# Prologue reordered: first head-maxima transpose ahead of the folded output bias on the shared misc bank, with the related PE and DVE waits moved

A Trainium2 kernel in raw Bass, reviewed for correctness before it was run.

## The reference

~~~python
import numpy as np
import jax
import jax.numpy as jnp
def _softmax(x, axis=-1):
    return jax.nn.softmax(x, axis=axis)
def _gelu(x):
    return jax.nn.gelu(x, approximate=True)
def _silu(x):
    return jax.nn.silu(x)
def _sigmoid(x):
    return jax.nn.sigmoid(x)
def _layernorm(x, axis=-1, eps=1e-05):
    m = jnp.mean(x, axis=axis, keepdims=True)
    v = jnp.var(x, axis=axis, keepdims=True)
    return (x - m) / jnp.sqrt(v + eps)
def _scatter_add(tgt, idx, src, axis=0):
    return tgt.at[idx].add(src)
def _segment_sum(src, seg, n):
    return jax.ops.segment_sum(src, seg, n)
kernel_name = 'mk_seq_preln_d1_jaxref_r8_c281ae'
def setup_inputs(seed: int=0):
    np.random.seed(seed)
    _w = jnp.asarray
    def _L0_attn_setup():
        import jax, jax.numpy as jnp
        import numpy as np
        N_EMBD = 128
        N_HEADS = 16
        HEAD_DIM = N_EMBD // N_HEADS
        NUM_BUCKETS = 32
        MAX_DISTANCE = 64
        def _relative_position_bucket(relative_position):
            rp = jnp.maximum(-relative_position, 0)
            max_exact = NUM_BUCKETS // 2
            is_small = rp < max_exact
            rp_f = jnp.maximum(rp, 1).astype(jnp.float32)
            large = max_exact + (jnp.log(rp_f / max_exact) / np.log(MAX_DISTANCE / max_exact) * (NUM_BUCKETS - max_exact)).astype(jnp.int32)
            large = jnp.minimum(large, NUM_BUCKETS - 1)
            return jnp.where(is_small, rp, large)
        key = jax.random.key(seed)
        ks = jax.random.split(key, 10)
        B, S = (2, 256)
        std = 1.0 / np.sqrt(N_EMBD)
        inp = {'hidden_states': jax.random.normal(ks[0], (B, S, N_EMBD), dtype=jnp.float32), 'Wq': jax.random.normal(ks[1], (N_EMBD, N_EMBD), dtype=jnp.float32) * std, 'bq': jnp.zeros((N_EMBD,), jnp.float32), 'Wk': jax.random.normal(ks[2], (N_EMBD, N_EMBD), dtype=jnp.float32) * std, 'bk': jnp.zeros((N_EMBD,), jnp.float32), 'Wv': jax.random.normal(ks[3], (N_EMBD, N_EMBD), dtype=jnp.float32) * std, 'bv': jnp.zeros((N_EMBD,), jnp.float32), 'Wo': jax.random.normal(ks[4], (N_EMBD, N_EMBD), dtype=jnp.float32) * std, 'bo': jnp.zeros((N_EMBD,), jnp.float32), 'rel_bias': jax.random.normal(ks[5], (NUM_BUCKETS, N_HEADS), dtype=jnp.float32) * 0.1}
        return inp
    _L0_attn_in = _L0_attn_setup()
    def _L0_ffn_setup():
        import jax, jax.numpy as jnp
        import numpy as np
        D_MODEL, D_FF, N_EXPERTS, TOP_K = (128, 512, 8, 2)
        B, S = (2, 256)
        key = jax.random.key(seed)
        ks = jax.random.split(key, 7)
        scale = 0.02
        return {'x': jax.random.normal(ks[0], (B, S, D_MODEL), dtype=jnp.float32), 'W1': jax.random.normal(ks[1], (N_EXPERTS, D_MODEL, D_FF), dtype=jnp.float32) * scale, 'b1': jnp.zeros((N_EXPERTS, D_FF), dtype=jnp.float32), 'W2': jax.random.normal(ks[2], (N_EXPERTS, D_FF, D_MODEL), dtype=jnp.float32) * scale, 'b2': jnp.zeros((N_EXPERTS, D_MODEL), dtype=jnp.float32), 'Wg': jax.random.normal(ks[3], (D_MODEL, N_EXPERTS), dtype=jnp.float32) * scale, 'bg': jnp.zeros((N_EXPERTS,), dtype=jnp.float32)}
    _L0_ffn_in = _L0_ffn_setup()
    _d = {'L0_attn_hidden_states': _L0_attn_in['hidden_states'], 'L0_attn_Wq': _L0_attn_in['Wq'], 'L0_attn_bq': _L0_attn_in['bq'], 'L0_attn_Wk': _L0_attn_in['Wk'], 'L0_attn_bk': _L0_attn_in['bk'], 'L0_attn_Wv': _L0_attn_in['Wv'], 'L0_attn_bv': _L0_attn_in['bv'], 'L0_attn_Wo': _L0_attn_in['Wo'], 'L0_attn_bo': _L0_attn_in['bo'], 'L0_attn_rel_bias': _L0_attn_in['rel_bias'], 'L0_ffn_W1': _L0_ffn_in['W1'], 'L0_ffn_b1': _L0_ffn_in['b1'], 'L0_ffn_W2': _L0_ffn_in['W2'], 'L0_ffn_b2': _L0_ffn_in['b2'], 'L0_ffn_Wg': _L0_ffn_in['Wg'], 'L0_ffn_bg': _L0_ffn_in['bg']}
    _x0 = _d['L0_attn_hidden_states']
    _d['L0_attn_hidden_states'] = jax.random.normal(jax.random.fold_in(jax.random.key(seed), 1), (16, 512, 128), dtype=_x0.dtype)
    del _x0
    return _d
def reference(L0_attn_hidden_states, L0_attn_Wq, L0_attn_bq, L0_attn_Wk, L0_attn_bk, L0_attn_Wv, L0_attn_bv, L0_attn_Wo, L0_attn_bo, L0_attn_rel_bias, L0_ffn_W1, L0_ffn_b1, L0_ffn_W2, L0_ffn_b2, L0_ffn_Wg, L0_ffn_bg):
    def _L0_attn_ref(hidden_states, Wq, bq, Wk, bk, Wv, bv, Wo, bo, rel_bias):
        import jax, jax.numpy as jnp
        import numpy as np
        N_EMBD = 128
        N_HEADS = 16
        HEAD_DIM = N_EMBD // N_HEADS
        NUM_BUCKETS = 32
        MAX_DISTANCE = 64
        def _relative_position_bucket(relative_position):
            rp = jnp.maximum(-relative_position, 0)
            max_exact = NUM_BUCKETS // 2
            is_small = rp < max_exact
            rp_f = jnp.maximum(rp, 1).astype(jnp.float32)
            large = max_exact + (jnp.log(rp_f / max_exact) / np.log(MAX_DISTANCE / max_exact) * (NUM_BUCKETS - max_exact)).astype(jnp.int32)
            large = jnp.minimum(large, NUM_BUCKETS - 1)
            return jnp.where(is_small, rp, large)
        B, S, _ = hidden_states.shape
        def shape(x):
            return x.reshape(B, S, N_HEADS, HEAD_DIM).transpose(0, 2, 1, 3)
        scale = 1.0 / np.sqrt(HEAD_DIM)
        q = shape(hidden_states @ Wq + bq)
        k = shape(hidden_states @ Wk + bk)
        v = shape(hidden_states @ Wv + bv)
        scores = jnp.einsum('bhqd,bhkd->bhqk', q * scale, k)
        ctx = jnp.arange(S)[:, None]
        mem = jnp.arange(S)[None, :]
        bucket = _relative_position_bucket(mem - ctx)
        position_bias = rel_bias[bucket].transpose(2, 0, 1)[None]
        scores = scores + position_bias * 8.0
        attn = jax.nn.softmax(scores.astype(jnp.float32), axis=-1).astype(scores.dtype)
        ctx_out = jnp.einsum('bhqk,bhkd->bhqd', attn, v)
        ctx_out = ctx_out.transpose(0, 2, 1, 3).reshape(B, S, N_EMBD)
        return ctx_out @ Wo + bo
    def _L0_ffn_ref(x, W1, b1, W2, b2, Wg, bg):
        import jax, jax.numpy as jnp
        import numpy as np
        D_MODEL, D_FF, N_EXPERTS, TOP_K = (128, 512, 8, 2)
        B, S = (2, 256)
        Bx, Sx, d = x.shape
        E = W1.shape[0]
        logits = jnp.einsum('bsd,de->bse', x, Wg) + bg
        topk_scores, topk_idx = jax.lax.top_k(logits, TOP_K)
        topk_scores = jax.nn.softmax(topk_scores, axis=-1)
        tokens = x.reshape(-1, d)
        idx_flat = topk_idx.reshape(-1, TOP_K)
        sc_flat = topk_scores.reshape(-1, TOP_K)
        comb = (jax.nn.one_hot(idx_flat, E, dtype=x.dtype) * sc_flat[..., None]).sum(axis=1)
        h = jnp.einsum('td,edf->etf', tokens, W1) + b1[:, None, :]
        even = (jnp.arange(E) % 2 == 0)[:, None, None]
        a = jnp.where(even, jax.nn.gelu(h, approximate=False), jax.nn.silu(h))
        y = jnp.einsum('etf,efd->etd', a, W2) + b2[:, None, :]
        out = jnp.einsum('te,etd->td', comb, y)
        return out.reshape(Bx, Sx, d)
    x = L0_attn_hidden_states
    x = x + _L0_attn_ref(_layernorm(x, axis=-1), L0_attn_Wq, L0_attn_bq, L0_attn_Wk, L0_attn_bk, L0_attn_Wv, L0_attn_bv, L0_attn_Wo, L0_attn_bo, L0_attn_rel_bias)
    x = x + _L0_ffn_ref(_layernorm(x, axis=-1), L0_ffn_W1, L0_ffn_b1, L0_ffn_W2, L0_ffn_b2, L0_ffn_Wg, L0_ffn_bg)
    return x
_drawn_inputs = setup_inputs
def setup_inputs(seed=0):
    import zlib
    import numpy as np
    out = dict(_drawn_inputs(seed))
    spreads = {'L0_attn_bq': (0.0, 0.571),
     'L0_attn_bk': (0.0, 0.8),
     'L0_attn_bv': (0.0, 0.1),
     'L0_attn_bo': (0.0, 0.1),
     'L0_ffn_b1': (0.0, 0.468),
     'L0_ffn_b2': (0.0, 0.1),
     'L0_ffn_bg': (0.0, 0.1)}
    factors = {}
    for name, (base, spread) in spreads.items():
        noise = np.random.default_rng([zlib.crc32(name.encode()), seed]).standard_normal(out[name].shape)
        drawn = base * np.exp(spread * noise) if base else spread * noise
        out[name] = jnp.asarray(drawn.astype(out[name].dtype))
    for name, factor in factors.items():
        out[name] = (out[name] * factor).astype(out[name].dtype)
    return out
~~~

## The kernel before

This version passed the check below.

Parts that the change does not touch are left out, as marked.

~~~python
from contextlib import ExitStack
import numpy as np
import concourse.bass as bass
from concourse import mybir
from concourse.alu_op_type import AluOpType as ALU
F32 = mybir.dt.float32
BF16 = mybir.dt.bfloat16
F16 = mybir.dt.float16
I32 = mybir.dt.int32
U32 = mybir.dt.uint32
ACT = mybir.ActivationFunctionType
AXX = mybir.AxisListType.X
P = 128
S = 512
D = 128
H = 16
HD = D // H
T = S // P
BUCKETS = 32
FAR = 59
HALF = 64
NPARTS = 3
STACK = NPARTS * NPARTS * HD
STEPS = (S // HALF - 1) * NPARTS
ROWS1 = STACK + STEPS
ROWS2 = ROWS1 + NPARTS
UH = 8
BW = 2 * HALF - 6
B1W = P + HALF
FWD = 192
BIAS_SCALE = 16.0
LOW_SCALE = 2048.0
LEAD = 12
EPS = 1e-5
RSQRT_SEED = 1597463007.0
NEWTON = 3
LN_STEPS = 4 + 4 * NEWTON
E = 8
TOPK = 2
DFF = 512
FT = DFF // P
TILE = 2 * P
TJ = TILE // P
ROW = D + 4
ID_COL, W_COL = D, D + 1
C_IDS = 0
C_IOTA8 = C_IDS + T
C_SIGN = C_IOTA8 + E
C_BASE = C_SIGN + E
C_PADID = C_BASE + E
C_IOTA = C_PADID + TJ
DEEP = 4
# ... lines 53 to 60 left out
def layer(nc, ctx, nb, io, out):
    sb = lambda name, shape, dt: ctx.enter_context(nc.sbuf_tensor(name, shape, dt))
    pb = lambda name, shape, dt: ctx.enter_context(nc.psum_tensor(name, shape, dt))
    sem = lambda name: ctx.enter_context(nc.semaphore(name))
    dram = lambda name, shape, dt: nc.dram_tensor(name, shape, dt, kind="Internal").ap()
# ... lines 66 to 104 left out
    stats, mv, ln_a, ln_y, ln_t = (
        [sb(f"{name}{n}", shape, F32) for n in range(2)]
        for name, shape in (("stats", [P, T, 6]), ("mv", [P, T, 2]), ("ln_a", [P, T]), ("ln_y", [P, T]), ("ln_t", [P, T])))
    negm = [sb(f"negm{n}", [P, UH * T], F32) for n in range(2)]
    mrest = sb("mrest", [UH * T, P], F32)
    mparts = [sb(f"mparts{n}", [UH * T, NPARTS, P], BF16) for n in range(2)]
    delta = sb("delta", [STEPS, H], F32)
    dparts = sb("dparts", [STEPS, NPARTS, H], BF16)
# ... lines 113 to 151 left out
    pvp = pb("pvp", [P, S], F32)
    misc = pb("misc", [P, S], F32)
    bias_scr = dram("bias_scr", (H, S), F32)
    q_scr = [dram(f"q_scr{n}", (NPARTS, NPARTS, P, S), BF16) for n in range(2)]
    k_scr = [dram(f"k_scr{n}", (NPARTS, P, S), BF16) for n in range(2)]
    ctx_scr = [dram(f"ctx_scr{n}", (4, P, S), F32) for n in range(2)]
    m_scr = [dram(f"m_scr{n}", (NPARTS, UH * T, P), BF16) for n in range(2)]
    disp = dram("disp", (E * region + TILE, ROW), F32)
    b_scr = dram("b_scr", (NPARTS, E * DFF + E * D), BF16)
# ... lines 161 to 166 left out
    at += H * B1W
    steprows = flat0[0:STEPS, at:at + UH * S // 2].bitcast(BF16).rearrange("p (h s) -> p h s", h=UH)
    at += UH * S // 2
    stepmask = flat0[0:STEPS, at:at + S + NPARTS]
    at += S + NPARTS
# ... lines 172 to 198 left out
    xgtp = [s1p[n][:, 0:TILE] for n in range(2)]
    yp = [pvp[:, 0:TJ * D].rearrange("p (j d) -> p j d", j=TJ), misc[:, 0:TJ * D].rearrange("p (j d) -> p j d", j=TJ)]
    bias_consts_in = sem("bias_consts_in")
    consts_in = sem("consts_in")
# ... lines 203 to 211 left out
    steps_set = sem("steps_set")
    steps_out = [sem(f"steps_out{n}") for n in range(2)]
    static_in = [sem(f"static_in{n}") for n in range(2)]
    late_consts_in = sem("late_consts_in")
    band_set = sem("band_set")
    bqs_set = sem("bqs_set")
# ... lines 218 to 220 left out
    xn_set = sem("xn_set")
    misc_full = sem("misc_full")
    misc_free = sem("misc_free")
    parts_chain = sem("parts_chain")
# ... lines 225 to 245 left out
    x2_out = sem("x2_out")
    ln2_chain = sem("ln2_chain")
    rows_set = sem("rows_set")
    gate_chain = sem("gate_chain")
    gate_diff = sem("gate_diff")
    gate_exp = sem("gate_exp")
    chosen_set = sem("chosen_set")
    slots_set = sem("slots_set")
    dispatched = sem("dispatched")
    bcol_in = sem("bcol_in")
    bcol_chain = sem("bcol_chain")
    bcol_set = sem("bcol_set")
    bcol_out = sem("bcol_out")
    brow_in = sem("brow_in")
    dummy_set = sem("dummy_set")
    base_set = sem("base_set")
    w_in = sem("w_in")
    table_chain = sem("table_chain")
    pads_set = sem("pads_set")
    padded = sem("padded")
    tables_set = sem("tables_set")
    xg_in = [sem(f"xg_in{n}") for n in range(DEEP)]
    meta_set = sem("meta_set")
    xgt_full = sem("xgt_full")
    xgt_set = sem("xgt_set")
    h_full = sem("h_full")
    functions_set = sem("functions_set")
    silu_set = sem("silu_set")
    acts_set = sem("acts_set")
    y_full = sem("y_full")
    y_set = sem("y_set")
    y_out = sem("y_out")
    w1_in = [sem(f"w1_in{n}") for n in range(DEEP)]
    rows_doubled = sem("rows_doubled")
    dummy_out = sem("dummy_out")
    dispatch_started = sem("dispatch_started")
    stats_seen = sem("stats_seen")
    logits_seen = sem("logits_seen")
    split_started = sem("split_started")
    add_started = sem("add_started")
    apply_started = sem("apply_started")
    load_started = sem("load_started")
    double_started = sem("double_started")
    LAST = nb - 1
    STORES = (NPARTS, 1)
    PROLOGUE = ["xt0", "q0", "k0", "v0", "xt1", "q1", "k1", "bias", "m0"]
    SLOT = ["gate", "rank", "m_mid", "v", "xt", "q", "k", "out", "m_end", "rowst"]
    TAIL = ["gate_a", "rank_a", "out", "rowst", "gate_b", "rank_b"]
    def slot_jobs(b):
        jobs = list(SLOT)
        if b == 0:
            jobs = [j for j in jobs if j not in ("out", "rowst")]
        if b < 2:
            jobs = [j for j in jobs if j not in ("gate", "rank")]
        if b + 2 > LAST:
            jobs = [j for j in jobs if j not in ("xt", "q", "k")]
        if b == LAST:
            jobs = [j for j in jobs if j not in ("v", "m_end")]
        return jobs
    def misc_count(seq, job):
        if not seq.known:
            return len(PROLOGUE) + len(slot_jobs(0)) + len(slot_jobs(1)) + len(SLOT) * (seq.b - 2) + SLOT.index(job) + 1
        before = len(PROLOGUE) + sum(len(slot_jobs(b)) for b in range(min(seq.b, nb)))
        return before + (TAIL if seq.b > LAST else slot_jobs(seq.b)).index(job) + 1
    def out_count(seq):
        return misc_count(seq.next(1), "out")
    def head_no(seq, h):
        return H * seq.b + h
    def slots(emit, eng):
        emit(Seq(0, 0))
        emit(Seq(0, 1))
        if nb > 4:
            with eng.Fori(1, nb // 2 - 1) as i:
                emit(Seq(i, 0))
                emit(Seq(i, 1))
        emit(Seq(nb // 2 - 1, 0))
        emit(Seq(nb // 2 - 1, 1))
    def ahead(seq, h):
        g = h + LEAD
        s = seq.next(g // H)
        return None if s.known and s.b > LAST else (s, g % H)
    def s1_banks(seq, h):
        own = [s1p[n][:] for n in range(2)]
        return own + [s2p[1][:, n, :] for n in range(2)] if seq.known and seq.b == 0 and h < LEAD else own
    def unit_buf(seq, h):
        return 2 * seq.p + h // UH
    turns = -(-ntiles // DEEP)
    def tile_loop(emit, eng):
        emit(0)
        with eng.Fori(1, turns - 1) as m:
            emit(m)
# ... lines 337 to 379 left out
    def experts_products(pe):
# ... lines 381 to 384 left out
        def transpose_rows(n, k, m):
            pe.wait_ge(xg_in[k], 16 * (m + 1))
            at_least(pe, xgt_set, n - 1, n - 2)
            for j in range(TJ):
                mm = nc.tensor.transpose(xgtp[k % 2][:, P * j:P * j + P], xg[k][:, j, 0:D], ident[:])
            mm.then_inc(xgt_full, 1)
        def hidden(n, k, m):
# ... lines 392 to 394 left out
            for f in range(FT):
                nc.tensor.matmul(hp[k % 2][:, f, :], w1t[k][:, P * f:P * f + P], xgt[k % 2], start=True, stop=False)
                mm = nc.tensor.matmul(hp[k % 2][:, f, :], b1t[k][:, P * f:P * f + P], ones3[:], start=False, stop=True)
            mm.then_inc(h_full, 1)
        def back(n, k):
# ... lines 400 to 402 left out
            for j in range(TJ):
                for f in range(FT):
                    nc.tensor.matmul(yp[k % 2][:, j, :], acts[k % 2][:, f, P * j:P * j + P], w2[:, bass.ds(off + P * f, D)],
                                     start=(f == 0), stop=False)
                mm = nc.tensor.matmul(yp[k % 2][:, j, :], ones3[:, 0:P], b2rows[:, bass.ds(off, D)], start=False, stop=True)
            mm.then_inc(y_full, 1)
        for n in range(2):
# ... lines 410 to 470 left out
    def ln1_apply(eng, seq):
        eng.wait_ge(ln_chain, LN_STEPS * seq.b + 2).then_inc(apply_started, 1)
        inverse_root(eng, 0, ln_chain, seq)
        if not (seq.known and seq.b == 0):
            before = seq.next(-1)
            count = 1 if before.known and before.b == 0 else (
                5 if before.known and before.b == 1 else misc_count(before.next(-2), "xt"))
            eng.wait_ge(misc_full, count).then_inc(apply_started, 1)
        for t in range(T):
            ins = eng.tensor_scalar(xn[:, t, :], xin[seq.p][:, t, :], mv[0][:, t, 0:1], ln_y[0][:, t:t + 1],
# ... lines 481 to 587 left out
    def _(sp):
# ... lines 589 to 594 left out
        def store_parts(seq):
            sp.wait_ge(qk_parts, 2 * seq.b + 1)
            for i in range(NPARTS):
                sp.dma_start(q_scr[seq.p][i].rearrange("j p s -> p j s"), qparts[:, i:i + 1, :].to_broadcast((P, NPARTS, S))).then_inc(qk_out[0], 16)
            sp.wait_ge(qk_parts, 2 * seq.b + 2)
            sp.dma_start(k_scr[seq.p].rearrange("i p s -> p i s"), kparts[:]).then_inc(qk_out[1], 16)
        def load_stack(seq, half):
            buf = 2 * seq.p + half
            if not (seq.known and seq.b < 2):
                sp.wait_ge(s2_full, 2 * (H * (seq.b - 2) + UH * (half + 1)))
            for k in range(2):
                sp.wait_ge(qk_out[k], 16 * STORES[k] * (seq.b + 1)).then_inc(load_started, 1)
# ... lines 607 to 627 left out
        sp.wait_ge(bias_out, 16)
        sp.dma_start(toep1, bass.AP(bias_scr.tensor, FWD, [[1, P], [S, H], [1, B1W]])).then_inc(toep_in, 16)
        for lo in (0, HALF):
            sp.dma_start(toep2[lo:lo + HALF], bass.AP(bias_scr.tensor, 0, [[1, HALF], [S, H], [1, BW]])).then_inc(toep_in, 16)
        for half in range(2):
            sp.wait_ge(steps_set, half + 1)
            for buf in (half, half + 2):
                sp.dma_start(qst[buf][STACK:ROWS1], steprows).then_inc(steps_out[half], 16)
            if half == 0:
                sp.dma_start(kst[0][STACK:ROWS2], static_rows).then_inc(static_in[0], 16)
                store_parts(Seq(0, 0))
                load_stack(Seq(0, 0), 0)
        for buf in range(1, 4):
            sp.dma_start(kst[buf][STACK:ROWS2], static_rows).then_inc(static_in[1], 16)
        load_stack(Seq(0, 0), 1)
        for dst, src in ((wg[:], io["wg"]), (order[:], io["order"]), (wo[:], io["wo"]),
                         (bg[:], io["bg"].rearrange("(o e) -> o e", o=1).to_broadcast((P, E))),
                         (bo[:], io["bo"].rearrange("(o d) -> o d", o=1).to_broadcast((P, D)))):
            sp.dma_start(dst, src).then_inc(late_consts_in, 16)
        sp.wait_ge(pads_set, 1)
        sp.dma_start(by_tile(disp[E * region:]), padrows[:]).then_inc(padded, 16)
# ... lines 649 to 681 left out
        def finish_ctx(seq):
# ... lines 683 to 690 left out
            sp.wait_ge(rden_out, 16 * (seq.b + 1))
            sp.dma_start(rdenb[:], rden_scr[seq.p].rearrange("(h o j) n -> h o (j n)", j=HD, o=1).to_broadcast((H, HD, S))).then_inc(norm_in, 16)
        def store_x2(seq):
            sp.wait_ge(misc_free, out_count(seq))
# ... lines 695 to 711 left out
        experts_loads(sp)
    @block.tensor
    def _(pe):
        filled = [0]
        def open_misc(count):
            if not (isinstance(count, int) and count == 1):
                pe.wait_ge(misc_free, count - 1)
        def job_xt(seq, count):
            open_misc(count)
            pe.wait_ge(xn_set, seq.b + 1)
            for t in range(T):
                mm = nc.tensor.transpose(misc[:, P * t:P * t + P], xn[:, t, :], ident[:])
            mm.then_inc(misc_full, 1)
        def job_project(seq, count, w, xt_count):
            open_misc(count)
            pe.wait_ge(misc_free, xt_count)
            nc.tensor.matmul(misc[:], w[:], xnt[seq.p][:], start=True, stop=True).then_inc(misc_full, 1)
        def job_v(seq, count):
            open_misc(count)
            for t in range(T):
                mm = nc.tensor.matmul(misc[:, D * t:D * t + D], xnt[seq.p][:, P * t:P * t + P], wv[:], start=True, stop=True)
            mm.then_inc(misc_full, 1)
        def job_m(seq, half, count):
            open_misc(count)
            pe.wait_ge(s1_free, 4 * (head_no(seq, UH * half) + UH))
            nc.tensor.transpose(misc[0:UH * T, 0:P], negm[half][:], ident[:]).then_inc(misc_full, 1)
        def job_out(seq, count):
            open_misc(count)
            pe.wait_ge(ctxt_set, seq.b + 1)
            for t in range(T):
                mm = nc.tensor.matmul(misc[:, D * t:D * t + D], ctxt[:, P * t:P * t + P], wo[:], start=True, stop=True)
            mm.then_inc(misc_full, 1)
        def job_rowst(seq, count):
            open_misc(count)
            pe.wait_ge(rows_set, seq.b + 1)
            for t in range(T):
                mm = nc.tensor.transpose(misc[:, P * t:P * t + P], rows[:, t, 0, 0:D], ident[:])
            mm.then_inc(misc_full, 1)
        def job_gate(seq, count):
            open_misc(count)
            for t in range(T):
                mm = nc.tensor.matmul(misc[:, E * t:E * t + E], rowst[:, P * t:P * t + P], wg[:], start=True, stop=True)
            mm.then_inc(misc_full, 1)
        def job_rank(seq, count):
            open_misc(count)
            pe.wait_ge(chosen_set, seq.b + 1)
            nc.tensor.matmul(misc[:, 0:(T + 1) * E], order[:, 0, :], chosenb[:].rearrange("p t e -> p (t e)"), start=True, stop=False)
            for d in range(1, T + 1):
                n = T + 1 - d
                mm = nc.tensor.matmul(misc[:, E * d:E * (T + 1)], order[:, 1, :], chosenb[:, 0:n, :], start=False, stop=(d == T))
            mm.then_inc(misc_full, 1)
        def max_scores(seq, h, tiles):
            buf, hh = unit_buf(seq, h), h % UH
            if h % UH == 0 and tiles[0] == 0:
                pe.wait_ge(stack_in[buf], (1 + NPARTS) * 16 * (seq.i + 1))
            for t in tiles:
                n = 4 * head_no(seq, h) + t
                banks = len(s1_banks(seq, h))
                if not (seq.known and n < banks):
                    pe.wait_ge(s1_free, n - banks + 1)
                lo = max(0, P * t - HALF)
                bank = s1_banks(seq, h)[t % banks]
                nc.tensor.matmul(bank, qst[buf][0:ROWS1, hh, P * t:P * t + P], kst[buf][0:ROWS1, hh, :],
                                 start=True, stop=False)
                nc.tensor.matmul(bank[:, lo:P * t + P], pick[:, 2, :], band1[:, h, lo - P * t + HALF:],
                                 start=False, stop=True).then_inc(s1_full, 1)
        def exp_scores(seq, h, pair):
            buf, hh = unit_buf(seq, h), h % UH
            n = 2 * head_no(seq, h) + pair
            if h % UH == 0 and pair == 0:
                pe.wait_ge(m_in[buf], 16 * (seq.i + 1))
            if not (seq.known and n < 2):
                pe.wait_ge(exp_done, n - 1)
            if seq.known and n == 1:
                pe.wait_ge(s1_free, 4 * LEAD)
            for j in range(2):
                t = 2 * pair + j
                out = s2p[pair][:, j, :]
                nc.tensor.matmul(out, kst[buf][:, hh, P * t:P * t + P], qst[buf][:, hh, :], start=True, stop=False)
                for g in range(2):
                    q0 = P * t + HALF * g
                    w = min(BW, S - q0)
                    mm = nc.tensor.matmul(out[:, q0:q0 + w], pick[:, g, :], band2[:, h, 0:w], start=False, stop=(g == 1))
            mm.then_inc(s2_full, 1)
        def weigh_values(seq, h):
            t, par = h % 4, (h // 4) % 2
            g = 4 * seq.b + h // 4
            if t == 0:
                pe.wait_ge(exp_done, 8 * (g + 1))
                if not (seq.known and g == 0):
                    pe.wait_ge(ctx_copied, g)
            for c in range(4):
                mm = nc.tensor.matmul(pvp[32 * c:32 * c + 32, :], vp[seq.p][:, t, 4 * (h // 4) + c, :],
                                      pt[par][:, c, t, :], start=(t == 0), stop=(t == T - 1))
            mm.then_inc(pv_done, 1)
        pe.wait_ge(bias_consts_in, 48)
        nc.tensor.matmul(s2p[0][0:H, 0, :], rel[:], onehot, start=True, stop=True).then_inc(bias_ps, 1)
        nc.tensor.matmul(s2p[1][0:STEPS, 0, 0:H], onehot[:, 0:1].to_broadcast((BUCKETS, STEPS)), rel[:], start=True, stop=True).then_inc(bias_ps, 1)
        pe.wait_ge(proj_in, 5 * 16)
        k = PROLOGUE.index("xt0") + 1
        job_xt(Seq(0, 0), k)
        job_project(Seq(0, 0), k + 1, wq, k)
        job_project(Seq(0, 0), k + 2, wk, k)
        pe.wait_ge(consts_in, 4 * 16)
        job_v(Seq(0, 0), k + 3)
        pe.wait_ge(static_in[0], 16)
        pe.wait_ge(steps_out[0], 32)
        pe.wait_ge(band1_set, 1)
        k = PROLOGUE.index("xt1") + 1
        for h in range(UH):
            max_scores(Seq(0, 0), h, range(T))
            if h == 0:
                job_xt(Seq(0, 1), k)
            if h == 1:
                job_project(Seq(0, 1), k + 1, wq, k)
            if h == 2:
                job_project(Seq(0, 1), k + 2, wk, k)
        pe.wait_ge(static_in[1], 48)
        pe.wait_ge(steps_out[1], 32)
        pe.wait_ge(late_consts_in, 5 * 16)
        open_misc(PROLOGUE.index("bias") + 1)
        nc.tensor.matmul(misc[:, 0:D], bv[:].to_broadcast((P, P)), wo[:], start=True, stop=True).then_inc(misc_full, 1)
        pe.wait_ge(band_set, 1)
        job_m(Seq(0, 0), 0, len(PROLOGUE))
        for h in range(UH, LEAD):
            max_scores(Seq(0, 0), h, range(T))
        def slot(seq):
            prev, nxt, inp = seq.next(-1), seq.next(1), seq.next(2)
            first = seq.known and seq.b == 0
            last = seq.known and seq.b == LAST
            inputs = not (seq.known and seq.b + 2 > LAST)
            for h in range(H):
                exp_scores(seq, h, 0)
                lead = ahead(seq, h)
                if lead:
                    max_scores(*lead, (0,))
                if h == 0 and not (seq.known and seq.b < 2):
                    job_gate(seq.next(-2), misc_count(seq, "gate"))
                if h == 2 and not (seq.known and seq.b < 2):
                    job_rank(seq.next(-2), misc_count(seq, "rank"))
                if h == 4:
                    job_m(seq, 1, misc_count(seq, "m_mid"))
                if h == 6 and not last:
                    job_v(nxt, misc_count(seq, "v"))
                if inputs:
                    if h == 8:
                        job_xt(inp, misc_count(seq, "xt"))
                    if h == 9:
                        job_project(inp, misc_count(seq, "q"), wq, misc_count(seq, "xt"))
                    if h == 10:
                        job_project(inp, misc_count(seq, "k"), wk, misc_count(seq, "xt"))
                if h == 12 and not last:
                    job_m(nxt, 0, misc_count(seq, "m_end"))
                if not first:
                    if h == 11:
                        job_out(prev, misc_count(seq, "out"))
                    if h == 15:
                        job_rowst(prev, misc_count(seq, "rowst"))
                behind = (seq, h - 4) if h >= 4 else (prev, h + 12)
                if lead:
                    max_scores(*lead, (1,))
                exp_scores(seq, h, 1)
                if lead:
                    max_scores(*lead, (2,))
                if h >= 4 or not first:
                    weigh_values(*behind)
                if lead:
                    max_scores(*lead, (3,))
        slots(slot, pe)
        end = Seq(LAST // 2, LAST % 2)
        for h in range(4):
# ... lines 883 to 891 left out
    def _(act):
        def copy_xt(seq, count):
            act.wait_ge(misc_full, count)
            nc.scalar.copy(xnt[seq.p][:], misc[:]).then_inc(misc_free, 1)
        def copy_q(seq, count):
            act.wait_ge(misc_full, count)
            if not (seq.known and seq.b == 0):
                act.wait_ge(qk_parts, 2 * seq.b - 1)
            nc.scalar.activation(q32[:], misc[:], ACT.Identity, bias=bqs[:], scale=HD ** -0.5).then_inc(misc_free, 1)
        def copy_k(seq, count):
            act.wait_ge(misc_full, count)
            if not (seq.known and seq.b == 0):
                act.wait_ge(qk_parts, 2 * seq.b)
            nc.scalar.activation(k32[:], misc[:], ACT.Identity, bias=bk[:], scale=1.0).then_inc(misc_free, 1)
        def copy_v(seq, count):
            act.wait_ge(misc_full, count)
            if seq.known and seq.b == 0:
                act.wait_ge(ones_set, 1)
            if not (seq.known and seq.b < 2):
                act.wait_ge(pv_done, 16 * (seq.b - 1))
            nc.scalar.copy(vp[seq.p][:, :, :, 0:HD], misc[:].rearrange("p (t h d) -> p t h d", t=T, h=H)).then_inc(misc_free, 1)
        def copy_rowst(seq, count):
            act.wait_ge(misc_full, count)
            nc.scalar.copy(rowst[:], misc[:]).then_inc(misc_free, 1)
        def gate_exponent(seq):
            act.wait_ge(gate_diff, seq.b + 1)
# ... lines 918 to 921 left out
        def load_maxima(seq, half):
            buf = 2 * seq.p + half
            act.wait_ge(m_out[half], 16 * (seq.b + 1))
            if not (seq.known and seq.b < 2):
                act.wait_ge(s2_full, 2 * (H * (seq.b - 2) + UH * (half + 1)))
            act.dma_start(qst[buf][ROWS1:ROWS2].rearrange("s h n -> s (h n)"),
                          m_scr[half].rearrange("s g n -> s (g n)")).then_inc(m_in[buf], 16)
# ... lines 929 to 939 left out
        for n in range(2):
            k = PROLOGUE.index(f"xt{n}") + 1
            copy_xt(Seq(0, n), k)
            copy_q(Seq(0, n), k + 1)
# ... lines 944 to 947 left out
        act.wait_ge(band_set, 1)
        act.wait_ge(steps_out[0], 32)
        act.wait_ge(steps_out[1], 32)
        act.wait_ge(bias_out, 16)
        store_maxima(Seq(0, 0), 0)
# ... lines 953 to 1001 left out
    def _(dve):
# ... lines 1003 to 1029 left out
        GATE_STEPS = 10
        def take_top(seq, count):
            link = chain_of(gate_chain, GATE_STEPS * seq.b)
            dve.wait_ge(misc_full, count)
            nc.vector.tensor_tensor(logits[:], misc[:, 0:T * E].rearrange("p (t e) -> p t e", t=T),
                                    bg[:].rearrange("p (o e) -> p o e", o=1).to_broadcast((P, T, E)), ALU.add).then_inc(misc_free, 1)
            dve.wait_ge(misc_free, count).then_inc(logits_seen, 1)
            for t in range(T):
# ... lines 1038 to 1040 left out
        def choose(seq):
# ... lines 1042 to 1046 left out
            link(nc.vector.tensor_tensor(
                chosen[:], choice[:].rearrange("p t (c o) -> p (t c) o", o=1).to_broadcast((P, T * TOPK, E)),
                numbers[:, C_IOTA8:C_IOTA8 + E].rearrange("p (o e) -> p o e", o=1).to_broadcast((P, T * TOPK, E)),
                ALU.is_equal))
            both = chosen[:].rearrange("p (t c) e -> p t c e", c=TOPK)
# ... lines 1052 to 1061 left out
        def place_rows(seq, count):
            n = GATE_STEPS * seq.b + 7
            def step(k, ins):
                ins.then_inc(gate_chain, 1)
                dve.wait_ge(gate_chain, n + k)
            dve.wait_ge(misc_full, count)
            step(1, nc.vector.tensor_tensor(place[:], misc[:, 0:T * E].rearrange("p (t e) -> p t e", t=T),
                                            counts[:].rearrange("p (o e) -> p o e", o=1).to_broadcast((P, T, E)), ALU.add))
            nc.vector.tensor_tensor(counts[:], counts[:], misc[:, T * E:(T + 1) * E], ALU.add).then_inc(misc_free, 1)
        def find_places(seq):
            n = GATE_STEPS * seq.b + 7
# ... lines 1073 to 1075 left out
            step(2, nc.vector.tensor_tensor(picked[:].rearrange("p (t c) e -> p t c e", c=TOPK), chosen[:].rearrange("p (t c) e -> p t c e", c=TOPK),
                                            place[:].rearrange("p t (o e) -> p t o e", o=1).to_broadcast((P, T, TOPK, E)), ALU.mult))
            step(3, nc.vector.tensor_reduce(slot_f[:], picked[:], AXX, ALU.add))
            if not (seq.known and seq.b == 0):
                dve.wait_ge(dispatched, 16 * TOPK * T * seq.b)
            nc.vector.tensor_copy(slot_i[:], slot_f[:]).then_inc(slots_set, 1)
        def split_m(seq, half, count):
            u = 2 * seq.b + half
            parts, src = mparts[half], misc[0:UH * T, 0:P]
            dve.wait_ge(misc_full, count)
            if not (seq.known and seq.b == 0):
                dve.wait_ge(m_out[half], 16 * seq.b)
# ... lines 1088 to 1090 left out
            dve.wait_ge(misc_free, count)
        def split_rest_of_m(seq, half):
            u = 2 * seq.b + half
            parts = mparts[half]
            nc.vector.tensor_copy(parts[:, 1, :], mrest[:]).then_inc(m_chain, 1)
            dve.wait_ge(m_chain, 2 * u + 2)
            nc.vector.tensor_tensor(parts[:, 2, :], mrest[:], parts[:, 1, :], ALU.subtract).then_inc(m_parts, 1)
        def take_maxima(seq, h, tiles=range(T)):
            half = h // UH
            for t in tiles:
                dve.wait_ge(s1_full, 4 * head_no(seq, h) + t + 1)
                nc.vector.tensor_reduce(negm[half][:, (h % UH) * T + t:(h % UH) * T + t + 1], s1_banks(seq, h)[t % len(s1_banks(seq, h))], AXX,
                                        ALU.max, negate=True).then_inc(s1_free, 1)
        def invert_sums(seq):
            dve.wait_ge(den_in, 16 * (seq.b + 1))
# ... lines 1106 to 1108 left out
        def add_residual(seq, count):
            dve.wait_ge(misc_full, count)
            dve.wait_ge(xres_set, seq.b + 1)
            if not (seq.known and seq.b == 0):
                dve.wait_ge(x2_out, 16 * seq.b)
                dve.wait_ge(rows_set, seq.b)
            nc.vector.tensor_tensor(x2[:].rearrange("p t d -> p (t d)"), misc[:], xres[:].rearrange("p t d -> p (t d)"),
                                    ALU.add).then_inc(misc_free, 1)
        chain = [0]
        def link(ins):
            chain[0] += 1
            ins.then_inc(bias_chain, 1)
            dve.wait_ge(bias_chain, chain[0])
        nc.vector.memset(token_base[:], 0.0)
        nc.vector.memset(chosenb[:], 0.0)
        nc.vector.memset(rows[:], 0.0)
        nc.vector.memset(padrows[:], 0.0).then_inc(dummy_set, 1)
        layernorm_rows(Seq(0, 0))
        dve.wait_ge(bias_ps, 2)
        dve.wait_ge(bias_consts_in, 48)
        link(nc.vector.tensor_copy(delta[:], s2p[1][0:STEPS, 0, 0:H]))
        link(nc.vector.tensor_copy(dparts[:, 0, :], delta[:]))
        link(nc.vector.tensor_tensor(drest[:], delta[:], dparts[:, 0, :], ALU.subtract))
        link(nc.vector.tensor_copy(dparts[:, 1, :], drest[:]))
        link(nc.vector.tensor_tensor(dparts[:, 2, :], drest[:], dparts[:, 1, :], ALU.subtract))
        link(nc.vector.tensor_scalar(dsel[:], dparts[:, 0, :], stepmask[:, S:S + 1], None, ALU.mult))
        for s in (1, 2):
            link(nc.vector.scalar_tensor_tensor(dsel[:], dparts[:, s, :], stepmask[:, S + s:S + s + 1], dsel[:], ALU.mult, ALU.add))
        for half in range(2):
            if half:
                k = PROLOGUE.index("q0") + 1
                split(dve, Seq(0, 0), 0, k, q32, qparts)
                split(dve, Seq(0, 0), 1, k + 1, k32, kparts)
                dve.wait_ge(steps_out[0], 32)
            for hh in range(UH):
                h = UH * half + hh
                ins = nc.vector.tensor_scalar(steprows[:, hh, :], stepmask[:, 0:S], dsel[:, h:h + 1], None, ALU.mult)
            ins.then_inc(steps_set, 1)
        dve.wait_ge(toep_in, 48)
        link(nc.vector.tensor_scalar(band1[:], toep1, 1.0 / BIAS_SCALE, None, ALU.mult))
        nc.vector.memset(band1[HALF:P, :, P:B1W], 0.0).then_inc(band1_set, 1)
        dve.wait_ge(consts_in, 4 * 16)
        nc.vector.tensor_copy(counts[:], numbers[:, C_BASE:C_BASE + E])
        dve.wait_ge(dummy_out, 16)
        nc.vector.tensor_copy(padrows[:, :, ID_COL], numbers[:, C_PADID:C_PADID + TJ]).then_inc(pads_set, 1)
        layernorm_rows(Seq(0, 1))
        for h in range(UH):
            take_maxima(Seq(0, 0), h)
        dve.wait_ge(late_consts_in, 5 * 16)
        dve.wait_ge(misc_full, PROLOGUE.index("bias") + 1)
        nc.vector.tensor_tensor(bo[:], bo[:], misc[:, 0:D], ALU.add).then_inc(bo_set, 1)
        dve.wait_ge(bo_set, 1).then_inc(misc_free, 1)
        for h in range(UH, LEAD):
            take_maxima(Seq(0, 0), h)
            if h == UH:
                split_m(Seq(0, 0), 0, len(PROLOGUE))
                split_rest_of_m(Seq(0, 0), 0)
        def slot(seq):
            prev, nxt, inp = seq.next(-1), seq.next(1), seq.next(2)
            first = seq.known and seq.b == 0
            last = seq.known and seq.b == LAST
            routed = not (seq.known and seq.b < 2)
            inputs = not (seq.known and seq.b + 2 > LAST)
            for h in range(H):
                lead = ahead(seq, h)
                if lead:
                    take_maxima(*lead, (0, 1))
                if h == 5:
                    split_rest_of_m(seq, 1)
                if h == 12 and not first:
                    ln2_collect(prev)
                if h == 13 and not last:
                    split_rest_of_m(nxt, 0)
                if routed:
                    if h == 1:
                        choose(seq.next(-2))
                    if h == 2:
                        weigh_choices(seq.next(-2))
                if inputs:
                    if h == 5:
                        ln1_measure(inp)
                if not first:
                    if h == 7:
                        invert_sums(prev)
                if lead:
                    take_maxima(*lead, (2,))
                if routed:
                    if h == 0:
                        take_top(seq.next(-2), misc_count(seq, "gate"))
                    if h == 2:
                        place_rows(seq.next(-2), misc_count(seq, "rank"))
                if h == 4:
                    split_m(seq, 1, misc_count(seq, "m_mid"))
                if not last:
                    if h == 12:
                        split_m(nxt, 0, misc_count(seq, "m_end"))
                if not first:
                    if h == 11:
                        add_residual(prev, misc_count(seq, "out"))
                if lead:
                    take_maxima(*lead, (3,))
                if h == 2 and routed:
                    find_places(seq.next(-2))
# ... lines 1212 to 1233 left out
    def _(pool):
# ... lines 1235 to 1237 left out
        def add_out_bias(seq):
            if seq.known and seq.b == 0:
                pool.wait_ge(bo_set, 1)
            pool.wait_ge(xres_in, 16 * (seq.b + 1))
            pool.tensor_tensor(xres[:], xres[:], bo[:].rearrange("p (o d) -> p o d", o=1).to_broadcast((P, T, D)),
                               ALU.add).then_inc(xres_set, 1)
        def double_rows(seq):
# ... lines 1245 to 1275 left out
        pool.wait_ge(band_set, 1)
        k = PROLOGUE.index("q1") + 1
        split(pool, Seq(0, 1), 0, k, q32, qparts)
        split(pool, Seq(0, 1), 1, k + 1, k32, kparts)
        split_biases()
        pool.wait_ge(late_consts_in, 5 * 16)
        def slot(seq):
            prev, nxt, inp = seq.next(-1), seq.next(1), seq.next(2)
# ... lines 1284 to 1352 left out
NAMES = {"x": "L0_attn_hidden_states", "wq": "L0_attn_Wq", "bq": "L0_attn_bq", "wk": "L0_attn_Wk", "bk": "L0_attn_bk",
# ... lines 1354 to 1360 left out
def kernel(**inputs):
# ... lines 1362 to 1369 left out
    io = {name: nc.dram_tensor(f"in_{name}", a.shape, mybir.dt.from_np(a.dtype), kind="ExternalInput").ap()
          for name, a in arrays.items()}
    out = nc.dram_tensor("out_rows", (nb * S + TILE, D), F32, kind="ExternalOutput").ap()
# ... lines 1373 to 1376 left out
~~~

## The change

The prologue should get the first eight heads' maxima to the split, store and reload path as early as possible. Therefore "m0" becomes job 8 on the `misc` PSUM bank and the folded bias product becomes job 9, issued just before the last leading head. PE's waits for the second half's static rows, the late constants and the second band move down to the places that first use them. DVE follows the same order: it splits the maxima right after head 7, takes heads 8 to 11, then adds the bias product into `bo`.

~~~diff
--- before.py
+++ after.py
@@ -287,9 +287,9 @@
     load_started = sem("load_started")
     double_started = sem("double_started")
     LAST = nb - 1
     STORES = (NPARTS, 1)
-    PROLOGUE = ["xt0", "q0", "k0", "v0", "xt1", "q1", "k1", "bias", "m0"]
+    PROLOGUE = ["xt0", "q0", "k0", "v0", "xt1", "q1", "k1", "m0", "bias"]
     SLOT = ["gate", "rank", "m_mid", "v", "xt", "q", "k", "out", "m_end", "rowst"]
     TAIL = ["gate_a", "rank_a", "out", "rowst", "gate_b", "rank_b"]
     def slot_jobs(b):
         jobs = list(SLOT)
@@ -825,17 +825,19 @@
             if h == 1:
                 job_project(Seq(0, 1), k + 1, wq, k)
             if h == 2:
                 job_project(Seq(0, 1), k + 2, wk, k)
-        pe.wait_ge(static_in[1], 48)
-        pe.wait_ge(steps_out[1], 32)
-        pe.wait_ge(late_consts_in, 5 * 16)
-        open_misc(PROLOGUE.index("bias") + 1)
-        nc.tensor.matmul(misc[:, 0:D], bv[:].to_broadcast((P, P)), wo[:], start=True, stop=True).then_inc(misc_full, 1)
+        job_m(Seq(0, 0), 0, PROLOGUE.index("m0") + 1)
+        for h in range(UH, LEAD):
+            if h == LEAD - 1:
+                pe.wait_ge(late_consts_in, 5 * 16)
+                open_misc(PROLOGUE.index("bias") + 1)
+                nc.tensor.matmul(misc[:, 0:D], bv[:].to_broadcast((P, P)), wo[:], start=True, stop=True).then_inc(misc_full, 1)
+            if h == UH:
+                pe.wait_ge(static_in[1], 48)
+                pe.wait_ge(steps_out[1], 32)
+            max_scores(Seq(0, 0), h, range(T))
         pe.wait_ge(band_set, 1)
-        job_m(Seq(0, 0), 0, len(PROLOGUE))
-        for h in range(UH, LEAD):
-            max_scores(Seq(0, 0), h, range(T))
         def slot(seq):
             prev, nxt, inp = seq.next(-1), seq.next(1), seq.next(2)
             first = seq.known and seq.b == 0
             last = seq.known and seq.b == LAST
@@ -1153,17 +1155,16 @@
         nc.vector.tensor_copy(padrows[:, :, ID_COL], numbers[:, C_PADID:C_PADID + TJ]).then_inc(pads_set, 1)
         layernorm_rows(Seq(0, 1))
         for h in range(UH):
             take_maxima(Seq(0, 0), h)
+        split_m(Seq(0, 0), 0, PROLOGUE.index("m0") + 1)
+        split_rest_of_m(Seq(0, 0), 0)
+        for h in range(UH, LEAD):
+            take_maxima(Seq(0, 0), h)
         dve.wait_ge(late_consts_in, 5 * 16)
         dve.wait_ge(misc_full, PROLOGUE.index("bias") + 1)
         nc.vector.tensor_tensor(bo[:], bo[:], misc[:, 0:D], ALU.add).then_inc(bo_set, 1)
         dve.wait_ge(bo_set, 1).then_inc(misc_free, 1)
-        for h in range(UH, LEAD):
-            take_maxima(Seq(0, 0), h)
-            if h == UH:
-                split_m(Seq(0, 0), 0, len(PROLOGUE))
-                split_rest_of_m(Seq(0, 0), 0)
         def slot(seq):
             prev, nxt, inp = seq.next(-1), seq.next(1), seq.next(2)
             first = seq.known and seq.b == 0
             last = seq.known and seq.b == LAST
~~~

## The check

The check is the build for the chip, then a run in the instruction-level simulator with its race detector on. The run must end, and the outputs must be finite and agree with the reference within bounds. The ways it can end:

A. it passes
B. a data race: two accesses to the same memory (SBUF, PSUM or DRAM) that nothing orders, a PSUM bank conflict among them
C. a semaphore race: a wait that different increments can meet, or an increment or clear that is not ordered with a wait and can change what the wait sees
D. deadlock or hang: instructions wait on each other for ever, whether the build finds the cycle, the simulator stops, or the run times out
E. NaN or inf turns up in an output or on the way
F. wrong values: finite, but they differ from the reference by more than the check allows
G. a read of memory that was never written or still holds another tile's data, or an access out of bounds
H. the build refuses the kernel: no space, an operand or instruction that the hardware rules do not allow, or a check of the builder such as low-precision accumulation
I. the chip stops the program with an error

## The review, before the run

**Job numbers on `misc`.** This is the riskiest part, because `misc_full` and `misc_free` are shared counters whose targets come from positions in `PROLOGUE`. The new order is xt0=1, q0=2, k0=3, v0=4, xt1=5, q1=6, k1=7, m0=8, bias=9. PE issues m0 with `job_m(Seq(0, 0), 0, PROLOGUE.index("m0") + 1)`, then bias with `open_misc(PROLOGUE.index("bias") + 1)`. DVE waits for 8 in `split_m` and for 9 before the `bo` add, so both engines follow the list. The length is still 9, so `misc_count` still gives "m_mid" of batch 0 as 10. The literal counts 1 and 5 in `ln1_apply` name xt0 and xt1, which did not move.

**The bank's reuse.**
- m0 is written after `misc_free` reaches 7, meaning ACT has copied k1.
- Bias is written after 8, and only the m0 split on DVE can supply that increment.
- "m_mid" waits for 9, which `dve.wait_ge(bo_set, 1).then_inc(misc_free, 1)` supplies after the bias has been read.

`split_m` ends with `dve.wait_ge(misc_free, count)`, which guards `mrest` for `split_rest_of_m`. PE saw 7 before it issued m0 and the bias increment comes later on DVE, so no other increment can satisfy 8 early.

**Deadlock.** m0 needs `s1_free` at 4*8 = 32, and DVE supplies this from heads 0 to 7 before it waits on m0. It also needs k1 copied, which the old bias job already needed at the same point. PE then runs heads 8, 9 and 10 while DVE takes them. Before head 11, PE waits for `misc_free` 8, given by DVE before it took head 8, and for `late_consts_in`. SP issues those loads after `load_stack(Seq(0, 0), 1)`, which waits on nothing that PE does later. Bias and head 11 follow, and DVE takes head 11 before it waits for bias. No cycle appears.

**Operands of heads 8 to 11.** Within the iteration for `h == UH`, `static_in[1]` and `steps_out[1]` are waited for before `max_scores`. `stack_in[1]` is waited for inside it. `band1_set` was waited for before head 0. `late_consts_in` covers `wg`, `order`, `wo`, `bg` and `bo`, none of which a score product reads. `wo` is read by the bias product, directly after that wait.

**The later `band_set` wait.** This place deserves the least trust, because the old wait also stood before m0 and heads 8 to 11. Its visible PE use is `band2` in `exp_scores`, and the wait still stands before `slots(slot, pe)`. It also still precedes the first overwrite of `s2p[0]`. `max_scores` reads `band1`, `pick`, `qst` and `kst`. It writes `s1p` and both banks of `s2p[1]`, as heads 0 to 7 already did without this wait. m0 reads `negm[0]` and `ident`, the latter already used by xt0. ACT waits for `band_set`, both `steps_out` and `bias_out` itself before `store_maxima`, so its later writes do not rely on PE's wait. DVE's moved work touches `mparts[0]`, `mrest`, `negm[1]` and `bo`. The first three are separate SBUF tensors in the shown code; `bo` is loaded by SP and covered by the late-constants wait.

**`negm` and `qst`.** Heads 8 to 11 write `negm[1]`, so they do not disturb m0's source. `negm[0]` is rewritten only by the next batch's heads, after DVE has seen m0 complete. `load_maxima` writes `qst[0]` rows 93 to 95. Early score products read rows 0 to 92, and heads 8 to 11 use `qst[1]`.

**`bo`.** Pool waits for `bo_set` before its first use. The add now comes later, but nothing in DVE's prologue needs a result of that use.

**PSUM groups.** The bias product falls between complete `max_scores` calls and targets another bank. At pair 1 of head 0, `exp_scores` still waits for `s1_free` 48 before using `s2p[1]`.

**Numerics.** Operands and arithmetic are unchanged; only order moves. No new shape, dtype or allocation appears. What remains open is some omitted line that depends on the old order.

A 93%, B 2.5%, C 1%, D 2%, E 0.3%, F 0.6%, G 0.3%, H 0.2%, I 0.1%

Forecast: A

## The result

The version passed the check.

## Which parts matter

Each of these was run through the same check:

- the change without its part at lines 291 to 291 (from `PROLOGUE = ["xt0", "q0", "k0", "v0", "xt1", "q1", "k1", "bias", "m0"]`) of the kernel before: deadlocked ("DeadlockException: Deadlock detected! / simulate(): machine quiescent with 17 timeline(s) still parked — deadlock: /   core 0 I-1209: parked on SemWait { wait: SyncWait { sync_type: semaphore, id: 125, ant_name: Some("misc_free"), wait_mode: sem_ge_imm, wait_value: Some(8), wait_reg: None }, receive_overhead_ns: 12 }")
- the change without its part at lines 829 to 837 (from `pe.wait_ge(static_in[1], 48)`) of the kernel before: deadlocked ("DeadlockException: Deadlock detected! / simulate(): machine quiescent with 21 timeline(s) still parked — deadlock: /   core 0 I-1212: parked on DeviceAcquire { device: Engine { engine: PE, component: WAIT_STAGE }, role: OTHER, parts: DeviceParts { mask: 65535, mode: 0 } }")
- the change without its part at lines 1157 to 1157 (from `dve.wait_ge(late_consts_in, 5 * 16)`) of the kernel before: deadlocked ("DeadlockException: Deadlock detected! / simulate(): machine quiescent with 38 timeline(s) still parked — deadlock: /   core 0 I-1227: parked on DeviceAcquire { device: Engine { engine: PE, component: WAIT_STAGE }, role: OTHER, parts: DeviceParts { mask: 65535, mode: 0 } }")

## Why

The change holds because three places agree on one order: the list `PROLOGUE`, PE's issue order and DVE's order of consumption. The full version passed. Each of the three runs with a part left out deadlocked.

**Job numbers on `misc`.** In the new list m0 is job 8 and bias is job 9.
- For m0, `open_misc` waits for `misc_free` at 7, the seven copies of xt0 to k1.
- For bias it waits for 8. That increment can come only from the m0 split, because bias's own release comes later on DVE: `dve.wait_ge(bo_set, 1).then_inc(misc_free, 1)`.
- So neither product overwrites a bank that is still being read.

**Run without the list edit.** Here m0 is number 9 and bias number 8. PE reaches `job_m` first in its code and waits for `misc_free` at 8, with only 7 releases made. DVE's next use of the bank is `split_m`, which waits for `misc_full` at 9 and sees 7. DVE's bias add, whose release could be the eighth, stands after `split_m`, and PE's bias product stands after `job_m`. The message names exactly this wait: `misc_free`, `wait_value: Some(8)`.

**Run without PE's new order.** PE reaches the bias product first, as number 9, and waits for `misc_free` at 8. DVE reaches `split_m` first and waits for `misc_full` at 8. PE would issue m0, the eighth job, only after bias. Each waits for the other. The message shows only PE's wait stage occupied and names no semaphore, so this rests on counting the code.

**Run without the text inserted before line 1157.** DVE goes from head 7 straight to `misc_full` at 9, with `s1_free` at 32. PE has issued m0 and goes on to head 8. In the prologue `s1_banks` gives four banks, so score n waits for `s1_free` at n - 3. Head 8 (n = 32 to 35) needs at most 32 and runs. Head 9's first tile, n = 36, needs 33. Bias stands after that in PE's code, before head 11, so `misc_full` stays at 8. A deeper ring would not help: bias would then wait for `misc_free` at 8, which needs the m0 split that DVE has not made. Keeping DVE's old lines at 1161 to 1165 would stall at the same point, because they also come after the bias wait. The message again names no semaphore.

In the passing version DVE splits m0 and takes heads 8 to 11 before it waits for bias. Bias needs `misc_free` at 8, given before head 8 is taken. Head 11's last tile, n = 47, needs `s1_free` at 44, which is all of head 10.

**`negm[0]`.** m0 reads it only after `s1_free` reaches 32. DVE's next write to it is for batch 1's head 0, after DVE has seen `misc_full` at 8 in program order.

**`band_set`.** PE's wait now stands after the leading heads but still before `slots(slot, pe)`. In the printed code `band2` is first read in `exp_scores`; `max_scores` reads `band1`, which `pe.wait_ge(band1_set, 1)` covers. The full run with the race detector supports this. Leaving out only that move was not run.

The evidence shows the three parts depend on each other. It does not show that the new order is faster, or what happens with the removal at 1161 to 1165 left out alone (not run).

## On a chip

A simulator pass leaves open the timing on silicon and whether the semaphores keep PE, ACT and DVE off one `misc` bank at the same moment there. The Trainium skill's page "PSUM — Partial Sum Buffer" says the hardware does not arbitrate such a collision: it reports an error and can return wrong data. In the changed code both m0 and the bias product wait for the previous reader's release of `misc`, so no new exposure is visible, but no run on a chip is shown.

## The review in hindsight

The forecast was right. The deciding step was the first paragraph, which numbered all nine jobs and matched m0 = 8 and bias = 9 against both engines' order. The deadlock paragraph then showed that `misc_free` 8 is "given by DVE before it took head 8". The three deadlocked runs turn on these same counts and on DVE's place in the sequence.

One step was thinner than it should have been. "PE then runs heads 8, 9 and 10 while DVE takes them" gave no numbers for the four-bank ring. `pe.wait_ge(s1_free, n - banks + 1)` with four banks lets PE only one head past DVE. By reading, that is where PE stops in the run without DVE's inserted block, at n = 36. The conclusion stood because DVE takes heads 8 to 11 before it waits for bias.

The review gave the least trust to the later `band_set` wait. It closed that with the right lines, and the passing run agrees. The left-out parts failed in the job order, which the review had ranked first in risk.

## What to carry to other kernels

When two jobs that share a counted buffer swap places, check three things together: the list that numbers them, the producer's issue order and the consumer's order. In the runs above, leaving out the list edit, PE's part or DVE's inserted block deadlocked the kernel. Also count how far the producer can run before the consumer must release a bank: a consumer that waits for a later job without draining the ring in between stops the producer short of that job when more fills come before it than the ring has free banks.
